# A change to a kernel

A Trainium2 kernel in raw Bass. Each change is traced through the code before it is run; then its result is given, and at the end why.

## The inputs

From the reference program:

~~~python
kernel_name = 'mk_audio_tower_d1_tok_audfeat256_r4_f00f58'
~~~

The reference program's inputs, by name, type and shape:

~~~text
x: float32 [8, 4, 750]
L0_tok_W1: float32 [64, 4]
L0_tok_b1: float32 [64]
L0_tok_W2: float32 [64, 64]
L0_tok_b2: float32 [64]
L0_tok_W3: float32 [64, 4]
L0_tok_b3: float32 [64]
L0_tok_W4: float32 [64, 64]
L0_tok_b4: float32 [64]
L0_attn_wqv_w: float32 [1536, 64]
L0_attn_wqv_b: float32 [1536]
L0_attn_wk: float32 [8, 64]
L0_attn_fanin_w: float32 [64, 64]
L0_attn_fanin_b: float32 [64]
L0_ffn_Wg: float32 [8, 64]
L0_ffn_bg: float32 [8]
L0_ffn_W1: float32 [8, 256, 64]
L0_ffn_b1: float32 [8, 256]
L0_ffn_W2: float32 [8, 64, 256]
L0_ffn_b2: float32 [8, 64]
~~~

## The kernel

This version passes the check below. Parts that the changes do not touch are left out, as marked.

~~~python
import concourse.bass as bass
from concourse import mybir
from contextlib import ExitStack
F32 = mybir.dt.float32
BF16 = mybir.dt.bfloat16
ALU = mybir.AluOpType
ACT = mybir.ActivationFunctionType
AX = mybir.AxisListType
B, DIMS, L, D = 8, 4, 750, 64
TOK = B * L
ROUNDS = 8
HALF = L // 2
CH = 125
NC = TOK // CH
NH = 8
HP = NH // 2
# ... lines 17 to 41 stand in the diff
NVC = TC // VCH
PRODUCTS = ((0, 0), (0, 1), (1, 0), (1, 1), (0, 2), (2, 0))
LOW = -3.0e38
# ... lines 45 to 65 stand in the diff
    def flat_ext(self, k, lo, hi):
        return self.ext[k][lo:hi, :, :, :, :].rearrange("p k h t r -> p (k h t r)")
# ... lines 68 to 93 stand in the diff
            cols = slice(head * D, head * D + D)
            for h in range(2):
                row = b * HALF + h * TC
                queue.dma_start(self.vf[g][32 * j:32 * j + 32, h * HBLK:(h + 1) * HBLK - 1, :],
                                scratch_v[bass.ds(row, 32 * (HBLK - 1)), cols]
                                .rearrange("(t p) d -> p t d", p=32)).then_inc(into, 16)
                queue.dma_start(self.vf[g][32 * j:32 * j + LBLK, (h + 1) * HBLK - 1, :],
# ... lines 101 to 107 stand in the diff
    with whole:
        def sbuf(ctx, name, shape, dt=F32):
            return ctx.enter_context(nc.sbuf_tensor(name, shape, dt))
        def psum(ctx, name, shape):
# ... lines 112 to 127 stand in the diff
        w4d = sbuf(ctx, "w4d", [128, D])
        w3b = sbuf(ctx, "w3b", [7, D])
        select32 = sbuf(ctx, "select32", [128, 128])
        ht = sbuf(ctx, "ht", [128, TC])
        avg = sbuf(ctx, "avg", [128, 128])
        ident = sbuf(ctx, "ident", [128, 128])
        w32 = sbuf(ctx, "w32", [128, 3 * NH * D])
        bq = sbuf(ctx, "bq", [128, HP])
# ... lines 136 to 147 stand in the diff
            x10 = sbuf(inner, "x10", [128, B // 2, HALF])
            x7 = at.flat_ext(0, 0, 7)[:, 0:TOK]
# ... lines 150 to 154 left out
            cleared = semaphore(inner, "cleared")
# ... lines 156 to 164 left out
            with nc.Block() as block:
# ... lines 166 to 184 left out
                def _(pool):
                    pool.memset(state[:, :, 0:1], 0.0).then_inc(zeroed, 1)
# ... lines 187 to 193 stand in the diff
                    pe.wait_ge(zeroed, 3)
                    def into(b, h, lo=0, hi=128):
# ... lines 196 to 262 left out
                def _(vec):
                    links = [0]
                    def link(ins):
                        links[0] += 1
                        ins.then_inc(chain, 1)
                        vec.wait_ge(chain, links[0])
# ... lines 269 to 290 left out
                    vec.tensor_tensor(wkr[:, :], wkc[:, :], wks[:, :], ALU.mult)
                    link(vec.tensor_scalar(wka[:, :], wka[:, :], TINY, None, ALU.max))
# ... lines 293 to 302 stand in the diff
                    vec.tensor_tensor(bqw[:, :], bq[:, :], wkr[:, :], ALU.mult).then_inc(signs_made, 1)
# ... lines 304 to 307 left out
        with ExitStack() as inner:
            cen = sbuf(inner, "cen", [128, TC])
            sq = sbuf(inner, "sq", [128, TC])
            std = sbuf(inner, "std", [CH, NCC, 2])
# ... lines 312 to 324 stand in the diff
            px = psum(inner, "px", [128, 512])
            py = psum(inner, "py", [128, 512])
# ... lines 327 to 330 left out
            std_made = semaphore(inner, "std_made")
# ... lines 332 to 336 left out
            signed_kept = semaphore(inner, "signed_kept")
            zero_set = semaphore(inner, "zero_set")
            ks_sum = semaphore(inner, "ks_sum")
            ks_kept = semaphore(inner, "ks_kept")
            part = semaphore(inner, "part")
# ... lines 342 to 349 left out
            def cols(c):
                return slice(c * EC, (c + 1) * EC)
# ... lines 352 to 357 left out
            def bank(c):
                return (px, py)[c % 2]
            NSTEP = 3 * (NQC - 1)
            rows_v = scratch_v.rearrange("(h c p) d -> c p h d", h=2, p=VCH)
            rows_ks = scratch_ks.rearrange("(h k) (b a t) -> k a h b t", k=3, b=B, a=2)
            with nc.Block() as block:
                @block.sync
                def _(sp):
                    for c in range(NVC):
                        if not on_act(c):
                            sp.wait_ge(v_made, 2 * c + 2)
# ... lines 369 to 381 stand in the diff
                def _(pe):
# ... lines 383 to 392 left out
                    def spread(c):
                        pe.wait_ge(rstd_made, c + 1)
                        for k in range(SUB):
                            for h in range(2):
                                mm = pe.matmul(px[64 * h:64 * h + 64, k * CH:(k + 1) * CH],
                                               rstd[:, SUB * c + k, h:h + 1].to_broadcast([CH, D]),
                                               ident[0:CH, 0:CH], start=True, stop=True)
                        mm.then_inc(spread_made, 1)
                    def sums(c):
                        if c == 0:
                            pe.wait_ge(x_made, NQC)
# ... lines 404 to 410 stand in the diff
                            (mean, var, spread)[u % 3](1 + u // 3)
# ... lines 412 to 422 left out
                    def v(k):
                        pe.wait_ge(x_made, -(-(k + 1) * VCH // EC))
                        for f in range(2):
                            if k:
                                pe.wait_ge(v_made, 2 * k - 1 + f)
                            for h in range(2):
                                mm = pe.matmul(pv[f][0:VCH, h, :], xt[64 * h:64 * h + 64, k * VCH:(k + 1) * VCH],
                                               w32[64 * h:64 * h + 64, (1 + f) * 512:(2 + f) * 512], start=True, stop=True)
                            mm.then_inc(v_sum, 1)
                    pe.wait_ge(eps_set, 3)
# ... lines 433 to 442 stand in the diff
                    spread(0)
                    pe.wait_ge(signed_kept, 2)
# ... lines 445 to 451 left out
                def _(pool):
                    pool.memset(eps[:, :], EPS).then_inc(eps_set, 1)
# ... lines 454 to 469 stand in the diff
                    pool.wait_ge(part, 1)
                    pool.tensor_tensor(ks32, ks32, kparts[0], ALU.subtract).then_inc(part, 1)
                    pool.wait_ge(part, 2)
                    pool.tensor_copy(kparts[1], ks32).then_inc(part, 1)
                    pool.wait_ge(part, 3)
                    pool.tensor_tensor(ks32, ks32, kparts[1], ALU.subtract).then_inc(part, 1)
# ... lines 476 to 482 stand in the diff
                        act.wait_ge(cen_made, c + 1)
                        act.activation(sq[:, cols(c)], cen[:, cols(c)], ACT.Square).then_inc(sq_made, 1)
                    def root(c):
                        act.wait_ge(var_sum, c + 1)
                        act.activation(std[:, SUB * c:SUB * c + SUB, :], py[0:CH, 0:2 * SUB].rearrange("p (k a) -> p k a", a=2),
# ... lines 488 to 494 stand in the diff
                        if u < NSTEP and u % 3 == 1:
# ... lines 496 to 510 left out
                    def first_pair(part):
# ... lines 512 to 519 left out
                        at.load_part(part, act, 0, 0, 0, scratch_x, scratch_qk, scratch_ks, scratch_v)
# ... lines 521 to 529 stand in the diff
                        for n in queries_of(k):
# ... lines 531 to 538 left out
                def _(vec):
# ... lines 540 to 562 left out
                    for k in range(NVC):
# ... lines 564 to 582 stand in the diff
        sums_made = semaphore(ctx, "sums_made")
        bank_set = semaphore(ctx, "bank_set")
        ex_made = semaphore(ctx, "ex_made")
        z_made = semaphore(ctx, "z_made")
        rz_made = semaphore(ctx, "rz_made")
        a_made = semaphore(ctx, "a_made")
        ext_made = semaphore(ctx, "ext_made")
# ... lines 590 to 601 stand in the diff
            return buf.rearrange("p j c -> p (j c)")
        with nc.Block() as block:
            @block.sync
            def _(sp):
                sp.sem_inc(group_done, NG)
                sp.sem_inc(ex_made, 1)
                sp.sem_inc(a_made, 1)
                sp.sem_inc(o_kept, 1)
                for k in range(NQS):
# ... lines 611 to 616 stand in the diff
                    for part in range(NPARTS):
# ... lines 618 to 625 left out
            def _(pe):
                def back(T, g, t, b):
                    pe.wait_ge(a_made, T + 3)
                    if t == 0:
# ... lines 630 to 649 stand in the diff
                def sums(g, b):
                    pe.wait_ge(pair_in[g], b * (16 * NLOADS) + 16 * NLOADS)
# ... lines 652 to 658 stand in the diff
                    bank = sc[t % 2]
                    pe.wait_ge(bank_set, T + 1)
# ... lines 661 to 692 stand in the diff
# ... lines 693 to 701 left out
            def _(act):
                def finish(par, done):
                    act.wait_ge(ring_free, done)
                    act.activation(ex[par][:, :].rearrange("p (h c) -> p h c", h=2)[:, :, 0:HALF], sc[par][:, :, 0:HALF],
                                   ACT.Exp, scale=-2.0 / D ** 0.5,
                                   accum_out=zsum[:, par:par + 1]).then_inc(ex_made, 1)
# ... lines 708 to 735 stand in the diff
                def invert(T, par):
                    vec.wait_ge(z_made, T + 2)
                    vec.reciprocal(rz[:, par:par + 1], rz[:, par:par + 1]).then_inc(rz_made, 1)
                def scale(T, par):
                    vec.wait_ge(rz_made, T + 2)
                    vec.tensor_scalar(ex[par][:, :], ex[par][:, :], rz[:, par:par + 1], None,
                                      ALU.mult).then_inc(a_made, 1)
                def turn(T, n, g, t):
                    vec.wait_ge(a_made, T + 3)
# ... lines 745 to 750 stand in the diff
                                  ex[t % 2][:, :]).then_inc(ext_made, 1)
                def keep(n, g, slot):
                    vec.wait_ge(group_done, n * NG + 4)
# ... lines 754 to 758 left out
                def pair(b, g):
                    n = b * 2 + g
                    vec.wait_ge(pair_in[g], b * (16 * NLOADS) + 16 * NLOADS)
                    vec.wait_ge(halves_made, n + 1)
# ... lines 763 to 776 stand in the diff
                                invert(T, par)
                            if due(A_AT, i, t):
                                scale(T, par)
                            if due(EXT_AT, i, t):
                                if t:
                                    turn(T, n, g, t - 1)
                                else:
# ... lines 784 to 790 stand in the diff
                T = NPAIR * NT - 1
                add_one(T, 1)
                invert(T, 1)
# ... lines 794 to 802 stand in the diff
# ... lines 803 to 810 left out
        fbc = sbuf(ctx, "fbc", [128, 1])
# ... lines 812 to 817 left out
        cen = sbuf(ctx, "cen_d", [128, EC])
        sq = sbuf(ctx, "sq_d", [128, EC])
# ... lines 820 to 826 left out
        part = [sbuf(ctx, f"part{k}", [128, EC]) for k in range(2)]
        acc = [sbuf(ctx, f"sum{k}", [128, EC]) for k in range(2)]
# ... lines 829 to 832 left out
        px = psum(ctx, "px_d", [128, 512])
        py = psum(ctx, "py_d", [128, 512])
# ... lines 835 to 843 left out
        h_made = semaphore(ctx, "h_made")
# ... lines 845 to 848 left out
        std_made = semaphore(ctx, "std_made_d")
# ... lines 850 to 865 left out
        relu_made = semaphore(ctx, "relu_made")
# ... lines 867 to 877 left out
        def cols(c):
            return slice(c * EC, (c + 1) * EC)
        with nc.Block() as block:
            @block.sync
            def _(sp):
# ... lines 883 to 888 stand in the diff
                sp.dma_start(first_of[:, :], A["first"].partition_broadcast(CH)).then_inc(w_gate, 16)
                sp.dma_start(w1t[:, :], A["w1t"]).then_inc(w_up, 16)
                sp.dma_start(b1c[:, :], A["b1c"]).then_inc(w_up, 16)
                sp.dma_start(pick32[:, :, :].rearrange("p e m -> p (e m)"), A["pick"]).then_inc(w_down, 16)
# ... lines 893 to 1085 left out
            @block.vector
# ... lines 1087 to 1093 stand in the diff
                    vec.wait_ge(chain, links[0])
                def gated(c):
                    vec.wait_ge(sg_made, c + 1)
# ... lines 1097 to 1103 stand in the diff
                    vec.tensor_tensor(cen[:, :], h2[:, cols(c)], px[:, 0:EC], ALU.subtract).then_inc(cen_made, 1)
# ... lines 1105 to 1110 left out
                def rows(buf):
                    return buf[:, :, :, :].rearrange("p c a e -> p (c a) e")
# ... lines 1113 to 1142 left out
                def add(n):
# ... lines 1144 to 1155 left out
                    else:
                        vec.wait_ge(y_added, n)
                        x = vec.tensor_tensor(acc[c % 2][:, :], acc[c % 2][:, :], part[n % 2][:, :], ALU.add)
# ... lines 1159 to 1164 stand in the diff
                    gated(c)
# ... lines 1166 to 1190 left out
def arrange(inputs):
# ... lines 1192 to 1202 left out
    both = np.concatenate([xf, xr, ones[0:2]])
    x10, w1b = np.zeros((128, B // 2, HALF), f), np.zeros((128, 2, 128), f)
    for k in range(4):
        w1b[32 * k:32 * k + 10, 0] = straight
        w1b[32 * k:32 * k + 10, 1] = np.roll(straight, D, axis=1)
        for p in range(B // 2):
            x10[32 * k:32 * k + 10, p] = both[:, p * 2 * L + k * HALF:p * 2 * L + (k + 1) * HALF]
# ... lines 1210 to 1217 stand in the diff
        half = slice(D * h, D * h + D)
# ... lines 1219 to 1226 left out
    return {
        "x10": x10.reshape(128, B // 2 * HALF), "x7": np.concatenate([xf, ones]),
        "w1b": w1b.reshape(128, 256), "w2d": np.concatenate([w2, w2]),
        "w4d": np.concatenate([w4, w4]), "w3b": np.concatenate([w3, b3, b4, b4]),
# ... lines 1231 to 1237 stand in the diff
        "w1t": np.concatenate([W1.transpose(2, 0, 1).reshape(D, NE * HID)] * 2),
# ... lines 1239 to 1256 left out
~~~

## The check

Each version is built for the chip and then run in the instruction-level simulator with its race detector on. The run must end, and the outputs must be finite and agree with the reference within bounds. A version can fail by a data race, a semaphore race, a deadlock, NaN or inf, wrong values, a read of memory that it has not written, or a refusal by the build. The simulator fills memory that was never written with NaN and refuses most reads of bytes that still belong to an earlier tile.

## Change 1, to the kernel above

~~~diff
--- before.py
+++ after.py
@@ -17,25 +17,28 @@
 NE, HID = 8, 256
 EPS = 1e-5
 HALF_NH = NH // 2
-ROWS = 16
-NT = -(-HALF // ROWS)
-LROWS = HALF - ROWS * (NT - 1)
+QUADS = 8
+QUARTER = HALF - HALF // 2
+NT = -(-QUARTER // QUADS)
+LQUADS = QUARTER - QUADS * (NT - 1)
+PART = D // 2
+COLS = 2 * QUARTER
 GROUP = 8
 NG = NT // GROUP
 HBLK = -(-HALF // 32)
 HPAD = 32 * HBLK
 NBLK = 2 * HBLK
 LBLK = HALF - 32 * (HBLK - 1)
-RING = 6
+RING = 5
 ACT_NUM, ACT_DEN = 7, 16
-WIN = 2 * ROWS + ROWS - 1
+WIN = 32 + QUADS - 1
 TINY = 2.0 ** -60
 TC = B * HALF
 EC = 500
 NQC = TC // EC
 NCC = TC // CH
 SUB = EC // CH
-NLOADS = 2 + 4 + 4 * HALF_NH + 4 * HALF_NH
+NLOADS = 1 + 4 + 16 + 8 * HALF_NH + 4 * HALF_NH
 NPARTS = 1 + 2 * HALF_NH
 NQS, NVS = HALF_NH, 3
 VCH = 120
@@ -45,21 +48,37 @@
 def reversed_half(buf, b):
     a = buf[64:128, b, L - 1:L]
     return bass.AP(a.tensor, a.offset, [list(a.ap[0]), [-HALF, 2], [-1, HALF]])
-def on_scalar(k):
+def on_scalar(i, part):
+    k = 2 * i + part
     return (k + 1) * ACT_NUM // ACT_DEN > k * ACT_NUM // ACT_DEN
-def made_before(k, scalar):
-    return sum(on_scalar(j) == scalar for j in range(k))
+def quads(t):
+    return LQUADS if t == NT - 1 else QUADS
+def merged(t):
+    return True
+def steps(t):
+    one = [(0, 2)] if merged(t) else [(0, 0), (0, 1)]
+    return one + [(i, part) for i in range(1, quads(t)) for part in range(2)]
+def scalar_step(i, part):
+    return part < 2 and on_scalar(i, part)
+def first_step(t):
+    return sum(len(steps(u)) for u in range(t))
+def made_before(t, k, scalar):
+    return sum(scalar_step(*step) == scalar for u in range(t) for step in steps(u)) \
+        + sum(scalar_step(*step) == scalar for step in steps(t)[:k])
+STEPS = first_step(NT)
+TURN = -(-STEPS // RING) * RING
 class Attention:
     def __init__(self, ctx, sbuf, semaphore):
-        self.qx = [sbuf(ctx, f"qx{k}", [128, HALF_NH, L]) for k in range(2)]
-        self.xs = [sbuf(ctx, f"xs{k}", [128, 2, HALF]) for k in range(2)]
-        self.ksum = [sbuf(ctx, f"ksum{k}", [128, L], BF16) for k in range(2)]
+        self.qx = [sbuf(ctx, f"qx{k}", [128, 2, HALF_NH, L]) for k in range(2)]
+        self.xs = [sbuf(ctx, f"xs{k}", [128, 2, 2, QUARTER]) for k in range(2)]
+        self.ksum = sbuf(ctx, "ksum", [128, L], BF16)
         self.vb = [sbuf(ctx, f"vb{k}", [128, NT, D]) for k in range(2)]
         self.vf = [sbuf(ctx, f"vf{k}", [128, NBLK, D]) for k in range(2)]
         self.ex = [sbuf(ctx, f"ex{k}", [128, 32 * NBLK]) for k in range(2)]
-        self.ext = [sbuf(ctx, f"ext{k}", [128, NBLK, 2, GROUP, ROWS]) for k in range(2)]
+        self.ext = [sbuf(ctx, f"ext{k}", [128, NBLK, 4, GROUP, QUADS]) for k in range(2)]
         self.pair_in = [semaphore(ctx, f"pair_in{k}") for k in range(2)]
         self.xs_stored = semaphore(ctx, "xs_stored")
+        self.h_stored = semaphore(ctx, "h_stored")
         self.ks_stored = semaphore(ctx, "ks_stored")
         self.q_stored = [semaphore(ctx, f"q_stored{k}") for k in range(NQS)]
         self.v_stored = [semaphore(ctx, f"v_stored{k}") for k in range(NVS)]
@@ -68,26 +87,34 @@
     def load_part(self, part, queue, n, b, g, scratch_x, scratch_qk, scratch_ks, scratch_v):
         into = self.pair_in[g]
         if part == 0:
-            queue.dma_start(self.ksum[g][0:3 * HALF_NH, :], scratch_ks[3 * HALF_NH * g:3 * HALF_NH * (g + 1),
-                                                                       bass.ds(b * L, L)]).then_inc(into, 16)
-            queue.dma_start(self.xs[g][:, 0, :], scratch_x[:, bass.ds(b, 1), :].rearrange("p o c -> p (o c)")).then_inc(into, 16)
-            for dup in range(2):
-                for k in range(2):
-                    queue.dma_start(self.qx[g][64 * dup:64 * dup + 64, k:HALF_NH:2, :],
-                                    scratch_qk[bass.ds(n * 2, 2), 64 * k:64 * k + 64, :]
-                                    .rearrange("o p c -> p o c")).then_inc(into, 16)
+            queue.dma_start(self.ksum[0:6 * HALF_NH, :], scratch_ks[6 * HALF_NH * g:6 * HALF_NH * (g + 1),
+                                                                    bass.ds(b * L, L)]).then_inc(into, 16)
+            for h in range(2):
+                for a in range(2):
+                    p0 = 32 * (2 * h + a)
+                    queue.dma_start(self.xs[g][p0:p0 + 32, 0, :, 0:QUARTER - a],
+                                    scratch_x[64 * h:64 * h + 64, bass.ds(b, 1), QUARTER * a:QUARTER * a + QUARTER - a]
+                                    .rearrange("(k w) o c -> w k (o c)", k=2)).then_inc(into, 16)
+            for part_w in range(2):
+                for dup in range(4):
+                    for k in range(2):
+                        row = 64 * k + PART * part_w
+                        queue.dma_start(self.qx[g][32 * dup:32 * dup + 32, part_w, k:HALF_NH:2, :],
+                                        scratch_qk[bass.ds(n * 2, 2), row:row + PART, :]
+                                        .rearrange("o p c -> p o c")).then_inc(into, 16)
         elif part <= HALF_NH:
             j = part - 1
             head = HALF_NH * g + j
             cols = slice(NH * D + head * D, NH * D + head * D + D)
             for h in range(2):
-                row = b * HALF + h * TC
-                p0 = 32 * j + ROWS * h
-                queue.dma_start(self.vb[g][p0:p0 + ROWS, 0:NT - 1, :],
-                                scratch_v[bass.ds(row, ROWS * (NT - 1)), cols]
-                                .rearrange("(t p) d -> p t d", p=ROWS)).then_inc(into, 16)
-                queue.dma_start(self.vb[g][p0:p0 + LROWS, NT - 1, :],
-                                scratch_v[bass.ds(row + ROWS * (NT - 1), LROWS), cols]).then_inc(into, 16)
+                for a in range(2):
+                    row = b * HALF + h * TC + QUARTER * a
+                    p0 = 32 * j + QUADS * (2 * h + a)
+                    queue.dma_start(self.vb[g][p0:p0 + QUADS, 0:NT - 1, :],
+                                    scratch_v[bass.ds(row, QUADS * (NT - 1)), cols]
+                                    .rearrange("(t p) d -> p t d", p=QUADS)).then_inc(into, 16)
+                    queue.dma_start(self.vb[g][p0:p0 + LQUADS - a, NT - 1, :],
+                                    scratch_v[bass.ds(row + QUADS * (NT - 1), LQUADS - a), cols]).then_inc(into, 16)
         else:
             j = part - 1 - HALF_NH
             head = HALF_NH * g + j
@@ -101,7 +128,8 @@
                                 scratch_v[bass.ds(row + 32 * (HBLK - 1), LBLK), cols]).then_inc(into, 16)
 def build(nc, A, out):
     scratch_qk = nc.dram_tensor("scratch_qk", (B * HP, 128, L), F32, kind="Internal").ap()
-    scratch_ks = nc.dram_tensor("scratch_ks", (NH * 3, TOK), BF16, kind="Internal").ap()
+    scratch_h = nc.dram_tensor("scratch_h", (128, TC), F32, kind="Internal").ap()
+    scratch_ks = nc.dram_tensor("scratch_ks", (2 * NH * 3, TOK), BF16, kind="Internal").ap()
     scratch_x = nc.dram_tensor("scratch_x", (128, B, HALF), F32, kind="Internal").ap()
     scratch_v = nc.dram_tensor("scratch_v", (TOK, 2 * NH * D), F32, kind="Internal").ap()
     whole = ExitStack()
@@ -112,16 +140,16 @@
             return ctx.enter_context(nc.psum_tensor(name, shape, F32))
         def semaphore(ctx, name):
             return ctx.enter_context(nc.semaphore(name))
-        hx = sbuf(whole, "hx", [128, B, HALF])
         oacc = sbuf(whole, "oacc", [128, 1 + B, HALF])
-        window = sbuf(whole, "window", [128, NH, WIN])
+        window = sbuf(whole, "window", [128, 2, NH, WIN])
+        ratio = sbuf(whole, "ratio", [128, NH])
         select = sbuf(whole, "select", [128, 128], BF16)
         with ExitStack() as middle:
             at = Attention(middle, sbuf, semaphore)
-            phase_tokens(nc, A, sbuf, psum, semaphore, at, hx, oacc, window, select, scratch_x, scratch_qk, scratch_ks, scratch_v)
-            phase_attend(nc, sbuf, psum, semaphore, at, oacc, window, select, scratch_x, scratch_qk, scratch_ks, scratch_v)
-        phase_feed(nc, A, out, sbuf, psum, semaphore, hx, oacc)
-def phase_tokens(nc, A, sbuf, psum, semaphore, at, hx, oacc, window, select, scratch_x, scratch_qk, scratch_ks, scratch_v):
+            phase_tokens(nc, A, sbuf, psum, semaphore, at, oacc, window, ratio, select, scratch_h, scratch_x, scratch_qk, scratch_ks, scratch_v)
+            phase_attend(nc, sbuf, psum, semaphore, at, oacc, window, ratio, select, scratch_x, scratch_qk, scratch_ks, scratch_v)
+        phase_feed(nc, A, out, sbuf, psum, semaphore, scratch_h, oacc)
+def phase_tokens(nc, A, sbuf, psum, semaphore, at, oacc, window, ratio, select, scratch_h, scratch_x, scratch_qk, scratch_ks, scratch_v):
     with ExitStack() as ctx:
         w1b = sbuf(ctx, "w1b", [128, 2, 128])
         w2d = sbuf(ctx, "w2d", [128, D])
@@ -136,12 +164,12 @@
         bqw = sbuf(ctx, "bqw", [128, HP])
         bv = sbuf(ctx, "bv", [128, 2 * NH * D])
         wkc = sbuf(ctx, "wkc", [128, HP])
-        wkd = sbuf(ctx, "wkd", [128, NH])
-        wka = sbuf(ctx, "wka", [128, NH])
+        wkd = sbuf(ctx, "wkd", [128, 2 * NH])
+        wka = sbuf(ctx, "wka", [128, 2 * NH])
         wks = sbuf(ctx, "wks", [128, HP])
         wkr = sbuf(ctx, "wkr", [128, HP])
         wqr = sbuf(ctx, "wqr", [128, HP, 2, D])
-        signs = sbuf(ctx, "signs", [128, HP, 2, NH])
+        signs = sbuf(ctx, "signs", [128, HP, 2, 2 * NH])
         weights = semaphore(ctx, "weights")
         signs_made = semaphore(ctx, "signs_made")
         with ExitStack() as inner:
@@ -187,7 +215,7 @@
                     pool.memset(last[:, :, 1:2], 0.0).then_inc(zeroed, 1)
                     pool.memset(last[:, :, L:L + 1], 0.0).then_inc(zeroed, 1)
                     pool.memset(signs[:, :, :, :], 0.0).then_inc(cleared, 1)
-                    pool.memset(window[:, :, :], 0.0).then_inc(cleared, 1)
+                    pool.memset(window[:, :, :, :], 0.0).then_inc(cleared, 1)
                 @block.tensor
                 def _(pe):
                     pe.wait_ge(loaded, 16 * NLOAD)
@@ -293,10 +321,15 @@
                     for a in range(2):
                         diag = signs[:, :, a, :]
                         for p in range(HP):
-                            vec.tensor_copy(diag[0:64, p, 2 * p:2 * p + 1], wks[0:64, p:p + 1])
-                            vec.tensor_copy(diag[64:128, p, 2 * p + 1:2 * p + 2], wks[64:128, p:p + 1])
-                    vec.tensor_copy(window[0:64, :, ROWS - 1], wka[0:64, :])
-                    vec.tensor_copy(window[64:128, :, 2 * ROWS - 1], wka[64:128, :])
+                            for k in range(4):
+                                head, lo = 2 * p + k // 2, PART * k
+                                at_k = 2 * HALF_NH * (head // HALF_NH) + HALF_NH * (k % 2) + head % HALF_NH
+                                vec.tensor_copy(diag[lo:lo + PART, p, at_k:at_k + 1], wks[lo:lo + PART, p:p + 1])
+                    for k in range(4):
+                        vec.tensor_copy(window[32 * k:32 * k + 32, :, :, QUADS - 1 + QUADS * k],
+                                        wka[32 * k:32 * k + 32, :].rearrange("p (a n) -> p a n", a=2))
+                    link(vec.reciprocal(ratio[:, :], wka[:, NH:2 * NH]))
+                    vec.tensor_tensor(ratio[:, :], ratio[:, :], wka[:, 0:NH], ALU.mult)
                     link(vec.tensor_scalar(wkr[:, :], wkr[:, :], TINY, None, ALU.max))
                     link(vec.reciprocal(wkr[:, :], wkr[:, :]))
                     link(vec.tensor_tensor(wkr[:, :], wkr[:, :], wks[:, :], ALU.mult))
@@ -312,13 +345,15 @@
             rstd = sbuf(inner, "rstd", [CH, NCC, 2])
             eps = sbuf(inner, "eps", [128, 1])
             hsum = sbuf(inner, "hsum", [128, 2])
-            xt = sbuf(inner, "xt", [128, TC])
-            wqs = sbuf(inner, "wqs", [128, 2, NH])
-            bqs = sbuf(inner, "bqs", [2 * NH, 1])
-            ks32 = cen[0:2 * NH, :]
-            kparts = [sq[0:2 * NH, k * TC // 2:(k + 1) * TC // 2].bitcast(BF16) for k in range(2)]
-            kparts.append(cen[64:64 + 2 * NH, 0:TC // 2].bitcast(BF16))
-            qs = [at.qx[1][:, k, :] for k in range(NQS)]
+            xt = oacc[:, 1:, :].rearrange("p b l -> p (b l)")
+            hx = at.flat_ext(1, 0, 128)[:, 0:TC]
+            h_made = semaphore(inner, "h_made")
+            wqs = sbuf(inner, "wqs", [128, 2, 2 * NH])
+            bqs = sbuf(inner, "bqs", [4 * NH, 1])
+            ks32 = cen[0:4 * NH, :]
+            kparts = [sq[0:4 * NH, k * TC // 2:(k + 1) * TC // 2].bitcast(BF16) for k in range(2)]
+            kparts.append(cen[64:64 + 4 * NH, 0:TC // 2].bitcast(BF16))
+            qs = [at.qx[1][:, 0, k, :] for k in range(NQS)]
             vs = [at.flat_ext(0, 0, VCH)[:, k * 2048:(k + 1) * 2048].rearrange("p (h c) -> p h c", h=2) for k in range(NVS)]
             pq = psum(inner, "pq", [128, 2, 512])
             pv = [psum(inner, f"pv{k}", [128, 2, 512]) for k in range(2)]
@@ -369,13 +404,15 @@
                             sp.dma_start(rows_v[c], vs[c % NVS]).then_inc(v_stored[c % NVS], 16)
                         if c == 11:
                             sp.wait_ge(x_made, NQC)
-                            sp.dma_start(scratch_x, xt[:, :].rearrange("p (b l) -> p b l", b=B)).then_inc(xs_stored, 16)
+                            sp.dma_start(scratch_x, xt.rearrange("p (b l) -> p b l", b=B)).then_inc(xs_stored, 16)
                         if c in (14, 15, 16):
                             k = c - 14
                             sp.wait_ge(part, (1, 3, 5)[k])
                             for a in range(2):
-                                sp.dma_start(rows_ks[k, a], kparts[k][NH * a:NH * a + NH, :]
+                                sp.dma_start(rows_ks[k, a], kparts[k][2 * NH * a:2 * NH * a + 2 * NH, :]
                                              .rearrange("h (b t) -> h b t", b=B)).then_inc(ks_stored, 16)
+                    sp.wait_ge(h_made, 1)
+                    sp.dma_start(scratch_h, hx).then_inc(at.h_stored, 16)
                     sp.wait_ge(xs_stored, 16)
                     sp.wait_ge(ks_stored, 96)
                 @block.tensor
@@ -404,7 +441,7 @@
                             pe.wait_ge(std_made, NQC)
                         if c >= 2:
                             pe.wait_ge(ks_kept, c - 1)
-                        pe.matmul(bank(c)[0:2 * NH, 0:EC], wqs[:, :, :].rearrange("p a h -> p (a h)"), xt[:, cols(c)],
+                        pe.matmul(bank(c)[0:4 * NH, 0:EC], wqs[:, :, :].rearrange("p a h -> p (a h)"), xt[:, cols(c)],
                                   start=True, stop=True).then_inc(ks_sum, 1)
                     def step(u):
                         if u < NSTEP:
@@ -433,10 +470,10 @@
                     mean(0)
                     pe.wait_ge(signs_made, 1)
                     for p in range(HP):
-                        pe.matmul(pq[:, 0, 0:NH], wqr[:, p, :, :].rearrange("p a d -> p (a d)"), signs[:, p, 0, :],
+                        pe.matmul(pq[:, 0, 0:2 * NH], wqr[:, p, :, :].rearrange("p a d -> p (a d)"), signs[:, p, 0, :],
                                   start=(p == 0), stop=(p == HP - 1))
                     for p in range(HP):
-                        mm = pe.matmul(pq[0:2 * NH, 1, 0:1], signs[:, p, :, :].rearrange("p a h -> p (a h)"), bq[:, p:p + 1],
+                        mm = pe.matmul(pq[0:4 * NH, 1, 0:1], signs[:, p, :, :].rearrange("p a h -> p (a h)"), bq[:, p:p + 1],
                                        start=(p == 0), stop=(p == HP - 1))
                     mm.then_inc(signed, 1)
                     var(0)
@@ -454,16 +491,17 @@
                     pool.tensor_copy(hsum[:, 0:1], avg[:, 0:1]).then_inc(eps_set, 1)
                     pool.tensor_copy(hsum[:, 1:2], avg[:, 127:128]).then_inc(eps_set, 1)
                     pool.memset(wqs[:, :, :], 0.0).then_inc(zero_set, 1)
-                    pool.memset(at.ksum[0][:, :], 0.0)
+                    pool.memset(at.ksum[:, :], 0.0)
+                    pool.memset(at.xs[0][:, :, :, :], 0.0)
                     pool.memset(at.vb[0][:, NT - 1, :], 0.0)
                     pool.memset(at.vf[0][:, HBLK - 1, :], 0.0)
                     pool.memset(at.vf[0][:, NBLK - 1, :], 0.0).then_inc(prepared, 1)
-                    pool.memset(at.ksum[1][:, :], 0.0)
+                    pool.memset(at.xs[1][:, :, :, :], 0.0)
                     pool.memset(at.vb[1][:, :, :], 0.0)
                     pool.memset(at.vf[1][:, :, :], 0.0)
                     pool.memset(at.ex[0][:, :], 0.0)
                     pool.memset(at.ex[1][:, :], 0.0)
-                    pool.memset(at.ext[1][:, :, :, :, :], 0.0)
+                    pool.memset(at.flat_ext(1, 0, 128)[:, TC:], 0.0)
                     pool.memset(oacc[:, 0, :], 0.0)
                     pool.wait_ge(ks_kept, NQC)
                     pool.tensor_copy(kparts[0], ks32).then_inc(part, 1)
@@ -476,7 +514,7 @@
                     pool.wait_ge(part, 4)
                     pool.tensor_copy(kparts[2], ks32).then_inc(part, 1)
                     pool.wait_ge(part, 5)
-                    pool.tensor_tensor(hx[:, :, :].rearrange("p b l -> p (b l)"), ht[:, :], xt[:, :], ALU.add)
+                    pool.tensor_tensor(hx, ht[:, :], xt, ALU.add).then_inc(h_made, 1)
                 @block.scalar
                 def _(act):
                     def square(c):
@@ -488,7 +526,7 @@
                                        ACT.Sqrt, bias=eps[0:CH, :]).then_inc(std_made, 1)
                     def sums(c):
                         act.wait_ge(ks_sum, c + 1)
-                        act.activation(ks32[:, cols(c)], bank(c)[0:2 * NH, 0:EC], ACT.Identity, bias=bqs[:, :]).then_inc(ks_kept, 1)
+                        act.activation(ks32[:, cols(c)], bank(c)[0:4 * NH, 0:EC], ACT.Identity, bias=bqs[:, :]).then_inc(ks_kept, 1)
                     def step(u):
                         if u < NSTEP and u % 3 == 0:
                             square(1 + u // 3)
@@ -521,9 +559,9 @@
                     square(0)
                     act.wait_ge(signed, 1)
                     act.wait_ge(zero_set, 1)
-                    act.copy(bqs[:, :], pq[0:2 * NH, 1, 0:1])
-                    act.copy(wqs[0:64, 0, :], pq[0:64, 0, 0:NH]).then_inc(signed_kept, 1)
-                    act.copy(wqs[64:128, 1, :], pq[64:128, 0, 0:NH]).then_inc(signed_kept, 1)
+                    act.copy(bqs[:, :], pq[0:4 * NH, 1, 0:1])
+                    act.copy(wqs[0:64, 0, :], pq[0:64, 0, 0:2 * NH]).then_inc(signed_kept, 1)
+                    act.copy(wqs[64:128, 1, :], pq[64:128, 0, 0:2 * NH]).then_inc(signed_kept, 1)
                     act.wait_ge(eps_set, 3)
                     root(0)
                     for k in range(NVC):
@@ -564,19 +602,22 @@
                         step(2 * k)
                         v(k)
                         step(2 * k + 1)
-def phase_attend(nc, sbuf, psum, semaphore, at, oacc, window, select, scratch_x, scratch_qk, scratch_ks, scratch_v):
+def phase_attend(nc, sbuf, psum, semaphore, at, oacc, window, ratio, select, scratch_x, scratch_qk, scratch_ks, scratch_v):
     with ExitStack() as ctx:
         ring = sbuf(ctx, "ring", [128, RING, HALF_NH, L])
         qx, xs, ksum, vb, vf, ex, ext = at.qx, at.xs, at.ksum, at.vb, at.vf, at.ex, at.ext
         pair_in = at.pair_in
         zsum = sbuf(ctx, "zsum", [128, 2])
         rz = sbuf(ctx, "rz", [128, 2])
+        kx = sbuf(ctx, "kx", [128, 2, NT])
         zero = oacc[0:8, 0, :]
         sc = [psum(ctx, f"sc{k}", [128, 2, 512]) for k in range(2)]
         acc = [psum(ctx, f"acc{k}", [128, 512]) for k in range(2)]
         kept = psum(ctx, "kept", [128, 2, 512])
         turn_c = semaphore(ctx, "turn_c")
         halves_made = semaphore(ctx, "halves_made")
+        low_made = semaphore(ctx, "low_made")
+        kx_made = semaphore(ctx, "kx_made")
         made_vec = semaphore(ctx, "made_vec")
         made_act = semaphore(ctx, "made_act")
         ring_free = semaphore(ctx, "ring_free")
@@ -590,12 +631,16 @@
         group_done = semaphore(ctx, "group_done")
         o_kept = semaphore(ctx, "o_kept")
         NPAIR = 2 * B
-        NA = made_before(HALF, True)
-        NV = HALF - NA
+        NA = made_before(NT - 1, STEPS, True)
+        NV = STEPS - NA
+        NM = sum(merged(t) for t in range(NT))
+        KX = 400
         EXP_AT, FILL_AT, Z_AT, RZ_AT, A_AT, EXT_AT, KEEP_AT = 6, 8, 9, 10, 12, 14, 15
         BACK_AT, FORWARD_AT = 2, 5
         def rows(t):
-            return LROWS if t == NT - 1 else ROWS
+            return len(steps(t))
+        def merges_before(t):
+            return sum(merged(u) for u in range(t))
         def due(place, i, t):
             return i == min(place, rows(t) - 1)
         def flat(buf):
@@ -611,6 +656,7 @@
                     sp.wait_ge(at.q_stored[k], 16 * len(range(k, B * HP, NQS)))
                 for k in range(NVS):
                     sp.wait_ge(at.v_stored[k], 16 * len(range(k, NVC, NVS)))
+                sp.wait_ge(at.h_stored, 16)
                 def load(n, b, g):
                     sp.wait_ge(group_done, n * NG + 1)
                     sp.sem_inc(turn_c, 1)
@@ -630,20 +676,21 @@
                         pe.wait_ge(o_kept, b * 2 + (g + 1))
                     for u in range(4):
                         h, w0 = u // 2, 32 * (u % 2)
-                        pe.matmul(acc[g][32 * u:32 * u + 32, 0:HALF], vb[g][:, t, w0:w0 + 32],
-                                  ex[t % 2][:, h * HPAD:h * HPAD + HALF],
+                        pe.matmul(acc[g][32 * u:32 * u + 32, 0:COLS], vb[g][:, t, w0:w0 + 32],
+                                  ex[t % 2][:, h * HPAD:h * HPAD + COLS],
                                   start=(t == 0), stop=False, skip_group_check=True)
                 def forward(T, g, q, part, parts):
                     if part == 0:
                         pe.wait_ge(ext_made, T + 2)
-                    cols = min(GROUP * ROWS, HALF - q * GROUP * ROWS)
+                    lo = q * GROUP * QUADS
+                    cols = min(GROUP * QUADS, QUARTER - lo)
                     buf = ext[(NG * g + q) % 2]
                     for k in range(part * NBLK // parts, (part + 1) * NBLK // parts):
                         for u in range(4):
                             h, w0 = u // 2, 32 * (u % 2)
-                            mm = pe.matmul(acc[g][32 * u:32 * u + 32, GROUP * ROWS * q:GROUP * ROWS * q + cols],
+                            mm = pe.matmul(acc[g][32 * u:32 * u + 32, 0:COLS].rearrange("p (a c) -> p a c", a=2)[:, :, lo:lo + cols],
                                            vf[g][:, k, w0:w0 + 32],
-                                           buf[:, k, h, :, :].rearrange("p t r -> p (t r)")[:, 0:cols],
+                                           buf[:, k, 2 * h:2 * h + 2, :, :].rearrange("p a t r -> p a (t r)")[:, :, 0:cols],
                                            start=False, stop=(q == NG - 1 and k == NBLK - 1), skip_group_check=True)
                     if part == parts - 1:
                         mm.then_inc(group_done, 1)
@@ -652,7 +699,13 @@
                     for h in range(2):
                         for j in range(HALF_NH):
                             mm = pe.matmul(kept[32 * j:32 * j + 32, h, 0:HALF], select[:, 32 * j:32 * j + 32],
-                                           ksum[g][:, h * HALF:(h + 1) * HALF], start=True, stop=True)
+                                           ksum[:, h * HALF:(h + 1) * HALF], start=True, stop=True)
+                    for j in range(HALF_NH):
+                        for part in range(2):
+                            mm = pe.matmul(kept[32 * j:32 * j + 32, 0, KX:KX + NT],
+                                           window[:, part, HALF_NH * g + j, QUADS - 1:QUADS + 31],
+                                           xs[g][:, 0, part, 0:QUARTER:QUADS], start=(part == 0), stop=(part == 1),
+                                           skip_group_check=True)
                     mm.then_inc(sums_made, 1)
                 def tile(n, g, t, b):
                     T = n * NT + t
@@ -661,32 +714,31 @@
                     if t == NT - 1:
                         pe.wait_ge(bank_set, (n + 1) * NT)
                         sums(1 - g, b + g)
-                    for i in range(rows(t)):
-                        k = ROWS * t + i
-                        if on_scalar(k):
-                            pe.wait_ge(made_act, n * NA + made_before(k + 1, True))
+                    for i, (quad, part) in enumerate(steps(t)):
+                        if scalar_step(quad, part):
+                            pe.wait_ge(made_act, n * NA + made_before(t, i + 1, True))
                         else:
-                            pe.wait_ge(made_vec, n * NV + made_before(k + 1, False))
-                        slot = (HALF * g + k) % RING
+                            pe.wait_ge(made_vec, n * NV + made_before(t, i + 1, False))
+                        slot = (first_step(t) + i) % RING
                         for h in range(2):
                             for j in range(HALF_NH):
                                 mm = pe.matmul(bank[32 * j:32 * j + 32, h, 0:HALF],
-                                               window[:, HALF_NH * g + j, ROWS - 1 - i:3 * ROWS - 1 - i],
+                                               window[:, min(part, 1), HALF_NH * g + j, QUADS - 1 - quad:QUADS + 31 - quad],
                                                ring[:, slot, j, h * HALF:(h + 1) * HALF],
                                                start=False, stop=(i == rows(t) - 1), skip_group_check=True)
-                        mm.then_inc(ring_free, 1)
+                        mm.then_inc(ring_free, 1 if t < NT - 1 or i < rows(t) - 1 else 1 + TURN - STEPS)
                         if i == BACK_AT:
                             if t >= 2:
                                 back(T - 2, g, t - 2, b)
                             else:
                                 back(T - 2, 1 - g, NT - 2 + t, b)
                         if i == FORWARD_AT and t % GROUP:
-                            part = t % GROUP - 1
                             if t >= GROUP:
-                                forward(n * NT + (t // GROUP * GROUP - 1), g, t // GROUP - 1, part, GROUP - 1)
+                                forward(n * NT + (t // GROUP * GROUP - 1), g, t // GROUP - 1, t % GROUP - 1, GROUP - 1)
                             else:
-                                forward(n * NT - 1, 1 - g, NG - 1, part, GROUP - 1)
+                                forward(n * NT - 1, 1 - g, NG - 1, t % GROUP - 1, GROUP - 1)
                 pe.matmul(acc[1][:, 0:HALF], zero[:, 0:128], zero[:, 0:HALF], start=True, stop=False, skip_group_check=True)
+                pe.matmul(acc[1][:, HALF:COLS], zero[:, 0:128], zero[:, 0:COLS - HALF], start=True, stop=False, skip_group_check=True)
                 for h in range(2):
                     mm = pe.matmul(sc[1][:, h, 0:HALF], zero[:, 0:128], zero[:, 0:HALF], start=True, stop=True)
                 mm.then_inc(ring_free, RING)
@@ -708,28 +760,46 @@
                 def pair(b, g):
                     n = b * 2 + g
                     act.wait_ge(pair_in[g], b * (16 * NLOADS) + 16 * NLOADS)
-                    act.mul(xs[g][:, 1, :], xs[g][:, 0, :], -0.5).then_inc(halves_made, 1)
+                    act.mul(xs[g][:, 1, :, :], xs[g][:, 0, :, :], -0.5).then_inc(halves_made, 1)
                     act.wait_ge(halves_made, n + 1)
                     for t in range(NT):
-                        for i in range(rows(t)):
-                            k = ROWS * t + i
-                            if on_scalar(k):
-                                act.wait_ge(ring_free, n * HALF + (k + 1))
-                                act.activation(flat(ring[:, (HALF * g + k) % RING, :, :]), flat(qx[g][:, :, :]), ACT.Abs,
-                                               bias=xs[g][:, 1, k:k + 1], scale=0.5).then_inc(made_act, 1)
+                        for i, (quad, part) in enumerate(steps(t)):
+                            k = first_step(t) + i
+                            c = QUADS * t + quad
+                            if scalar_step(quad, part):
+                                act.wait_ge(ring_free, n * TURN + (k + 1))
+                                act.activation(flat(ring[:, k % RING, :, :]), flat(qx[g][:, part, :, :]), ACT.Abs,
+                                               bias=xs[g][:, 1, part, c:c + 1], scale=0.5).then_inc(made_act, 1)
                             if due(EXP_AT, i, t):
-                                finish((t + 1) % 2, n * HALF + (ROWS * t + RING))
+                                finish((t + 1) % 2, n * TURN + (first_step(t) + RING))
                 with act.Fori(0, B) as b:
                     pair(b, 0)
                     pair(b, 1)
-                act.wait_ge(ring_free, NPAIR * HALF + RING)
-                finish((NT - 1) % 2, NPAIR * HALF + RING)
+                act.wait_ge(ring_free, NPAIR * TURN + RING)
+                finish((NT - 1) % 2, NPAIR * TURN + RING)
             @block.vector
             def _(vec):
-                def fill(n, par, pair, tiles):
-                    vec.wait_ge(sums_made, n + pair)
-                    vec.wait_ge(ex_made, n * NT + tiles)
-                    vec.tensor_copy(sc[par][:, :, 0:HALF], kept[:, :, 0:HALF]).then_inc(bank_set, 1)
+                def key_sums(pairs, g):
+                    vec.wait_ge(sums_made, pairs)
+                    vec.tensor_scalar(kx[:, g, :], kept[:, 0, KX:KX + NT], -0.5, None, ALU.mult).then_inc(kx_made, 1)
+                def fill(pairs, g, t, done):
+                    par = t % 2
+                    vec.wait_ge(kx_made, pairs)
+                    vec.wait_ge(ex_made, done)
+                    if merged(t):
+                        vec.tensor_scalar(sc[par][:, :, 0:HALF], kept[:, :, 0:HALF], kx[:, g, t:t + 1], None,
+                                          ALU.add).then_inc(bank_set, 1)
+                    else:
+                        vec.tensor_copy(sc[par][:, :, 0:HALF], kept[:, :, 0:HALF]).then_inc(bank_set, 1)
+                def both(n, g, t):
+                    slot = first_step(t) % RING
+                    c = QUADS * t
+                    for j in range(HALF_NH):
+                        vec.tensor_scalar(ring[:, slot, j, :], qx[g][:, 0, j, :], xs[g][:, 0, 0, c:c + 1],
+                                          ratio[:, HALF_NH * g + j:HALF_NH * g + j + 1], ALU.max, ALU.mult).then_inc(low_made, 1)
+                    vec.wait_ge(low_made, n * (HALF_NH * NM) + HALF_NH * (merges_before(t) + 1))
+                    vec.scalar_tensor_tensor(flat(ring[:, slot, :, :]), flat(qx[g][:, 1, :, :]), xs[g][:, 0, 1, c:c + 1],
+                                             flat(ring[:, slot, :, :]), ALU.max, ALU.add).then_inc(made_vec, 1)
                 def add_one(T, par):
                     vec.wait_ge(ex_made, T + 3)
                     vec.tensor_scalar(rz[:, par:par + 1], zsum[:, par:par + 1], 1.0, None, ALU.add).then_inc(z_made, 1)
@@ -745,6 +815,8 @@
                     if t == 0 and g == 0:
                         for k in range(NVS):
                             vec.wait_ge(at.v_stored[k], 16 * len(range(k, NVC, NVS)))
+                    if t == NT - 1 and g == 1:
+                        vec.wait_ge(at.h_stored, 16)
                     if t % GROUP == 0:
                         vec.wait_ge(group_done, n * NG + (t // GROUP + 3))
                     vec.transpose(ext[(NG * g + t // GROUP) % 2][:, :, :, t % GROUP, :],
@@ -763,14 +835,23 @@
                     for t in range(NT):
                         T = n * NT + (t - 1)
                         par = (t + 1) % 2
-                        for i in range(rows(t)):
-                            k = ROWS * t + i
-                            if not on_scalar(k):
-                                vec.wait_ge(ring_free, n * HALF + (k + 1))
-                                vec.tensor_scalar(flat(ring[:, (HALF * g + k) % RING, :, :]), flat(qx[g][:, :, :]),
-                                                  xs[g][:, 0, k:k + 1], xs[g][:, 1, k:k + 1], ALU.max, ALU.add).then_inc(made_vec, 1)
+                        for i, (quad, part) in enumerate(steps(t)):
+                            k = first_step(t) + i
+                            c = QUADS * t + quad
+                            if not scalar_step(quad, part):
+                                vec.wait_ge(ring_free, n * TURN + (k + 1))
+                            if part == 2:
+                                both(n, g, t)
+                            elif not scalar_step(quad, part):
+                                vec.tensor_scalar(flat(ring[:, k % RING, :, :]), flat(qx[g][:, part, :, :]),
+                                                  xs[g][:, 0, part, c:c + 1], xs[g][:, 1, part, c:c + 1],
+                                                  ALU.max, ALU.add).then_inc(made_vec, 1)
                             if due(FILL_AT, i, t):
-                                fill(n, (t + 1) % 2, 2 if t == NT - 1 else 1, t + 2)
+                                if t == NT - 1:
+                                    key_sums(n + 2, 1 - g)
+                                    fill(n + 2, 1 - g, 0, n * NT + (t + 2))
+                                else:
+                                    fill(n + 1, g, t + 1, n * NT + (t + 2))
                             if due(Z_AT, i, t):
                                 add_one(T, par)
                             if due(RZ_AT, i, t):
@@ -784,7 +865,8 @@
                                     turn(T, n, 1 - g, NT - 1)
                             if t == GROUP and due(KEEP_AT, i, t):
                                 keep(n, 1 - g, b + g)
-                fill(0, 0, 1, 1)
+                key_sums(1, 0)
+                fill(1, 0, 0, 1)
                 with vec.Fori(0, B) as b:
                     pair(b, 0)
                     pair(b, 1)
@@ -794,9 +876,11 @@
                 scale(T, 1)
                 turn(T, NPAIR, 1, NT - 1)
                 keep(NPAIR, 1, B)
-def phase_feed(nc, A, out, sbuf, psum, semaphore, hx, oacc):
+def phase_feed(nc, A, out, sbuf, psum, semaphore, scratch_h, oacc):
     with ExitStack() as ctx:
         h2 = sbuf(ctx, "h2", [128, TC])
+        hx = sbuf(ctx, "hx", [128, TC])
+        h_in = semaphore(ctx, "h_in")
         xt = sbuf(ctx, "xt_d", [128, TC])
         sg = sbuf(ctx, "sg", [128, TC])
         cp = sbuf(ctx, "cp", [128, TC], BF16)
@@ -883,6 +967,7 @@
                 sp.dma_start(fant[:, :], A["fant"]).then_inc(w_first, 16)
                 sp.dma_start(avg[:, :], A["avg"]).then_inc(w_first, 16)
                 sp.dma_start(fbc[:, :], A["fbc"]).then_inc(w_first, 16)
+                sp.dma_start(hx[:, :], scratch_h).then_inc(h_in, 16)
                 sp.dma_start(ident[:, :], A["ident"]).then_inc(w_gate, 16)
                 sp.dma_start(wgt[:, :], A["wgt"]).then_inc(w_gate, 16)
                 sp.dma_start(bg[:, :], A["bg"].partition_broadcast(CH)).then_inc(w_gate, 16)
@@ -1087,7 +1172,6 @@
             def _(vec):
                 links = [0]
                 flat = oacc[:, 1:, :].rearrange("p b l -> p (b l)")
-                hflat = hx[:, :, :].rearrange("p b l -> p (b l)")
                 def link(ins):
                     links[0] += 1
                     ins.then_inc(chain, 1)
@@ -1097,7 +1181,7 @@
                     vec.tensor_tensor(sg[:, cols(c)], flat[:, cols(c)], sg[:, cols(c)], ALU.mult).then_inc(g_made, 1)
                 def added(c):
                     vec.wait_ge(y_sum, c + 1)
-                    vec.scalar_tensor_tensor(h2[:, cols(c)], px[:, 0:EC], fbc[:, 0:1], hflat[:, cols(c)],
+                    vec.scalar_tensor_tensor(h2[:, cols(c)], px[:, 0:EC], fbc[:, 0:1], hx[:, cols(c)],
                                              ALU.add, ALU.add).then_inc(h_made, 1)
                 def center(c):
                     vec.wait_ge(mean_sum, c + 1)
@@ -1159,6 +1243,7 @@
                     x.then_inc(y_added, 1)
                 gated(0)
                 vec.wait_ge(w_first, 48)
+                vec.wait_ge(h_in, 16)
                 added(0)
                 center(0)
                 for c in range(1, NQC):
@@ -1210,8 +1295,10 @@
     w, bias, wk = g["L0_attn_wqv_w"], g["L0_attn_wqv_b"], g["L0_attn_wk"]
     select = np.zeros((128, 128), f)
     for p in range(128):
-        if not on_scalar(p % ROWS):
-            select[3 * (p // 32):3 * (p // 32) + 3, p] = -0.5
+        for part in range(2):
+            if not on_scalar(p % QUADS, part):
+                lo = 3 * (HALF_NH * part + p // 32)
+                select[lo:lo + 3, p] = -0.5
     avg, fant, pick = np.zeros((128, 128), f), np.zeros((128, 128), f), np.zeros((128, NE, 128), f)
     wgt = np.zeros((128, 2 * NE), f)
     for h in range(2):
@@ -1231,7 +1318,7 @@
         "ident": np.eye(128, dtype=f), "select": select, "avg": avg,
         "wqr": np.stack([wq, wq], 2).reshape(128, HP * 2 * D),
         "wqv": np.concatenate([w.T, w.T]), "bq": bias[0:NH * D].reshape(HP, 128).T, "bv": bias[NH * D:],
-        "wkc": wk.reshape(HP, 128).T, "wkd": np.concatenate([wk.T, wk.T]),
+        "wkc": wk.reshape(HP, 128).T, "wkd": np.tile(wk.reshape(NH, 2, PART).transpose(2, 1, 0).reshape(PART, 2 * NH), (4, 1)),
         "fant": fant, "fbc": np.concatenate([g["L0_attn_fanin_b"]] * 2)[:, None],
         "wgt": wgt, "bg": g["L0_ffn_bg"],
         "first": np.arange(NE, 0, -1).astype(f), "pick": pick.reshape(128, NE * 128),
~~~

### Trace

1. Hunks, in order.
- Constants: QUADS=8, QUARTER=188, NT=24, LQUADS=4, COLS=376, RING 6→5, WIN=39, NLOADS.
- Step helpers; `Attention` shapes (`qx`, `xs`, single `ksum`, `ext` as 4×GROUP×QUADS), `h_stored`.
- `load_part`: new slices.
- `scratch_h`, wider `scratch_ks`, `window`, `ratio`.
- Weight tiles `wkd`, `wka`, `signs`; `window` and `ratio` writes.
- Token phase: `xt` aliases `oacc`, `hx` aliases `ext[1]`, new `h_made`, 4*NH key-sum rows, pool memsets.
- Attend: `kx`, `low_made`, `kx_made`, `TURN`, `sums`, `tile`, `fill`, `both`, extra acc start.
- Feed: `hx` loaded with `h_in`.
- Host: `select`, `wkd`.

2. Step counts. A full tile has 1+14=15 steps, the last 1+6=7, so STEPS=23·15+7=352 and TURN=355. Scalar k values are 2,4,6,9,11,13,15. NA=23·7+3=164 and NV=188. `made_before(NT - 1, STEPS, True)` slices all 7 last steps, so it is the pair total. The merged step counts once for vector, and `both` increments `made_vec` once.

3. Does the ring stay right across pairs? The initial increment is 5. Step k waits n·355+k+1. In pair 0, k=5 waits 6, which is slot 0 freed by k=0. A middle trip, k=176, waits 177: k=171 freed. The last step, 351, increments by 1+3, giving 360. Pair 1, k=0 (slot 0, last used by k=350) waits 356, exactly the value after 350. k=1 waits 357, met only after 351, the last user of slot 1. k=5 waits 361, after pair 1's k=0. `finish` at t waits n·355+first_step(t)+5, all of tile t-1. No early release.

4. Can five slots deadlock? Act's finish at i=6 needs only PE's tile t-1. Vec's fill at i=8 needs that finish. PE's `back` at i=2 needs a scale from vec tile t-1, i=12. For the last tile every place becomes at most i=6, FORWARD_AT=5 included. `turn` for tile 16 waits 3n+5, reached by the forward ended in tile 15. KEEP_AT falls at i=14, after EXT_AT. Nothing waits on later work.

5. Load count: part 0 has 1+4+16=21, vb 8 per head, vf 4 per head: 21+32+16=69, equal to NLOADS. a=1 loads 187 keys: 184 plus LQUADS-1=3. `xs` column 187 is zero by memset, and the `vb` row stays zero from its memset.

6. Single `ksum`: can pair n's load overwrite pair n-1's sums? `load` waits group_done n·3+1. With the start at 3 and one phantom forward, that value comes when pair n-2's last forward ends, in tile 7 of pair n-1. `sums` for pair n-1 ran in tile 23 of pair n-2, earlier on PE, and matmuls complete in order. The same wait covers the KX matmul's read of `xs`.

7. Algebra. Ring holds ratio·max(q0,x0)+max(q1,x1), and the window uses `min(part, 1)`=1, giving w0·max0+w1·max1. The missing -x/2 terms come through `kx`: window slice 7:39 puts row group k at output 8k, moving columns 0:188:8 number 24. The -q/2 terms come through `select`, where quad 0 has both parts at -0.5; row 3(4·part+j) matches `at_k` and the 24·g slice. `ratio` divides `wka` part 0 by part 1 after the linked TINY clamp; its reciprocal is linked before the multiply.

8. PSUM. The Trainium skill's PSUM page says a start clears the bits over the bank and quadrant, not the data. In `sums`, KX part 0 starts in bank 0 after the 0:375 result is complete; part 1 then finds the KX bits set and adds. Columns 400–423 stay inside 512. PE waits `bank_set (n+1)*NT`, which follows every fill of pair n and thus the older `key_sums`; vec reads after `sums_made`. The second `acc[1][:, HALF:COLS]` start clears bits over zeros; the next write overwrites zeros, and later ones add. Harmless.

9. Key-sum counts: `key_sums(1, 0)` gives 1, pair 0's fills wait 1, and tile 23 calls key_sums(2,1) then fill(2,1,0,25). `low_made` wait is 96n+4(t+1), four increments per tile. Both pointer scalars of the max/mult are fp32.

10. Layout of acc: `back` reads ex columns up to 384+376=760<768; column 375 is padding zeroed once. Forward q=2 has lo=128, cols=60, output [32,2,60] against ext [.,2,60]. Column 375 takes finite dummy data and the output is HALF wide in its token meaning; the body of `keep` is partly left out. The transpose output, 24×4×8 per tile, has the input's 768 elements.

11. `hx` in `ext[1]`: 3000 of 6144 columns, the rest memset. The first turn is g=1, t=23, buffer (3+2)%2=1, and it waits `h_stored` 16. The phantom forward then multiplies leftover h values by `vf[1]`, still zero, since load(1) waits for that forward. Finite times zero is zero. Pool's add precedes `h_made`, SP stores after it, and SP waits `h_stored` before feed reads `scratch_h`; vec waits `h_in`.

12. `xt` in `oacc[:, 1:, :]`: the memset touches slot 0 only; SP waits `xs_stored` before the block ends, and keeps come later. Slices of the view stay legal.

13. Space in attend. Attention: 48000+6016+1500+12288+12288+6144+49152=135388. Whole: 13500+2496+32+256=16284. Ring 60000, kx 192, zsum and rz 16. Total 211880 against about 212,800 (208 KiB less small reserves): it fits by about 900. The old total was about 212148, so this is smaller. The second token scope is near 204.5 KB. The first scope's `state` and `last` are left out and its total cannot be formed.

14. Names: tokens now open `semaphore(inner, "h_made")` and feed has `semaphore(ctx, "h_made")`. Their lifetimes are disjoint. Other feed names carry `_d`, which hints at a uniqueness habit or rule. The Trainium skill does not say, so this stays a residual build risk.

15. Token matmuls: signs flatten to 32 columns, `pq[0:32,1,0:1]`, bank rows 0:32, kparts 32 rows starting at 0 or 64. `rows_ks` takes 16 rows per a, six stores, and the wait of 96 matches.

16. Weighing: no printed line shows a wrong count, address or order. The riskiest new access is the turn into `ext[1]` over h, closed by `vec.wait_ge(at.h_stored, 16)`. The ring wrap is closed by the `1 + TURN - STEPS` increment. The remaining doubts are the repeated semaphore name and the hidden first token scope, both refusals by the build if real. The forecast is a pass.

Verdict before the run: it passes the check (chance of passing: 72 in 100).

### Result

The version passed the check.

## Why change 1 passed

A near version failed with a data race:

~~~text
RaceCondition: Single-core race (core 0)
WRITE(ext1) without proper synchronization with prior op READ(ext1) that updates h_stored to 16, but this WRITE only waited on h_stored >= 0. The prior op is SDMA packets on HWDGE queue of SP (qSPDynamicHW) engines 0,1,2,3,4,5,6,7,8,9,10,11,12,13,14,15 (#43 on engine 0).
Prior Instruction I-825 :  SP DMACopy wait:S[h_made]>=1 out=[dt.float32@scratch_h_set:[[3000, 128], [1, 3000]]] in=[dt.float32@ext1_set:[[6144, 128], [1, 3000]]] queue=qSPDynamicHW mode=Copy oob_is_err=True cce_op=AluOpType.bypass single_packet=False ant_dge_precooked=True  update:S[h_stored]+=16
[cut]
~~~

From that version to this one:

~~~diff
--- before.py
+++ after.py
@@ -816,4 +816,5 @@
                         for k in range(NVS):
                             vec.wait_ge(at.v_stored[k], 16 * len(range(k, NVC, NVS)))
+                    if t == NT - 1 and g == 1:
                         vec.wait_ge(at.h_stored, 16)
                     if t % GROUP == 0:
~~~

The easiest place to break is the first write of `ext[1]` in the attend phase. The token phase keeps `hx` there (`hx = at.flat_ext(1, 0, 128)[:, 0:TC]`), and SP stores it to `scratch_h` with a DMA on which the token phase itself never waits.

In pair 0 at tile 0, vector calls `turn(T, n, 1 - g, NT - 1)`, so g=1 and t=23. The buffer index is (3·1 + 23//8) % 2 = 5 % 2 = 1, so this turn writes `ext[1]`. `if t == NT - 1 and g == 1:` followed by `vec.wait_ge(at.h_stored, 16)` holds it until the store has landed.

In the near version the same wait stood under `if t == 0 and g == 0:`. That condition is first met at the next turn, one tile later, which writes `ext[0]`. The message shows the consequence: I-825 reads `ext1_set` with 3000 columns of 6144, and the later WRITE of `ext1` had waited only for `h_stored >= 0`. The part of the message shown does not print the writing instruction. In the printed attend code the only write of `ext[1]` ahead of the misplaced wait is the `vec.transpose` of that first turn, and the repair changes only where that wait stands.

The rule comes from the message and the DMA skill page: only the full completion count shows that a DMA has finished with the bytes. SP's own `at.h_stored` wait covers the later reader of `scratch_h`, not vector's write.

On a chip. No chip run of this version is shown, and a pass in the simulator leaves that open.

The trace in hindsight. The forecast was right. Step 11 decided it: it names the first turn as g=1, t=23, finds buffer 1, and closes it with `h_stored` 16, which is the very wait the near version had misplaced. The recount of steps, ring values, loads, semaphores and the 211880 bytes agrees with the code. The pass settles step 14's doubt about the repeated semaphore name `h_made`, and the unprinted total of the first token scope in step 13. Step 5 leans on left-out waits for `prepared`, and step 10 on the partly hidden body of `keep`.

To carry over. When a change parks data in a buffer that a later phase reuses, find the first write of that buffer in the order the loop really makes its calls, the wrapped call for the previous pair included, and check that the wait on the outgoing DMA comes before that write.
